# A change to a kernel

A Trainium2 kernel in Tile for eight cores. Each change is traced through the code before it is run; then its result is given, and at the end why.

## The inputs

From the reference program:

~~~python
kernel_name = 'mk_prb_d2_jaxref_r8_932597'
~~~

The reference program's inputs, by name, type and shape, before any split over the cores:

~~~text
L0_attn_x: bfloat16 [2, 1024, 512]
L0_attn_Wq: bfloat16 [512, 512]
L0_attn_bq: bfloat16 [512]
L0_attn_Wk: bfloat16 [512, 16]
L0_attn_bk: bfloat16 [16]
L0_attn_Wv: bfloat16 [512, 16]
L0_attn_bv: bfloat16 [16]
L0_attn_Wo: bfloat16 [512, 512]
L0_attn_bo: bfloat16 [512]
L0_ffn_w_gate_up: bfloat16 [2752, 512]
L0_ffn_w_down: bfloat16 [512, 1376]
L1_attn_Wq: bfloat16 [512, 512]
L1_attn_Wk: bfloat16 [512, 128]
L1_attn_Wv: bfloat16 [512, 128]
L1_attn_Wo: bfloat16 [512, 512]
L1_ffn_W_base: bfloat16 [512, 512]
L1_ffn_b_base: bfloat16 [512]
L1_ffn_W_router: bfloat16 [8, 512]
L1_ffn_lora_A: bfloat16 [8, 16, 512]
L1_ffn_lora_B: bfloat16 [8, 512, 16]
~~~

## The kernel

This version passes the check below. Parts that the changes do not touch are left out, as marked.

~~~python
import numpy as np
from concourse import bass, mybir
BF = mybir.dt.bfloat16
F32 = mybir.dt.float32
U32 = mybir.dt.uint32
ACT = mybir.ActivationFunctionType
OP = mybir.AluOpType
EPS = 1e-5
WGU = 4 * 344
WMI = 4 * 81
WDN = 12 * 64
WLB = 64
# ... lines 13 to 28 left out
def _rope_tables():
    inv = 1.0 / 10000.0 ** (np.arange(0, 16, 2, dtype=np.float32) / np.float32(16))
    ang = np.arange(1024, dtype=np.float32)[:, None] * inv[None, :].astype(np.float32)
    cos, sin = np.cos(ang).astype(np.float32), np.sin(ang).astype(np.float32)
# ... lines 33 to 54 left out
def kernel(tc, ins, outs):
    nc = tc.nc
    out = outs[0]
    groups = [list(range(8))]
    x = ins["L0_attn_x"][:].rearrange("b n d -> (b n) d")
    from contextlib import ExitStack
# ... lines 61 to 67 stand in the diff
        psM = es.enter_context(tc.psum_pool(name="psM", bufs=2))
        def T(name, shape, dt=BF):
            return pool.tile(list(shape), dt, name=name)
        rope_d = nc.inline_tensor(_rope_tables(), name="rope_tab")
        core_d = nc.inline_tensor(_core_table(), name="core_tab")
# ... lines 73 to 76 left out
        every_d = T("every_d", [128, 8, WDN])
        every_m = T("every_m", [128, 8, WMI + WLB])
# ... lines 79 to 81 left out
        cc = es.enter_context(
            tc.collective(
                replica_groups=groups,
                shared_outs=[every_kv0[:], every_g0[:], every_g1[:], every_d[:], every_m[:], every_kv1[:], every_yB[:], every_yA[:]],
# ... lines 86 to 89 left out
        def bcast(k, dst, src):
            cc.remote_dma_broadcast_einops(dst, src, remote_sem=sems[k], repeat="R p f -> S p R f")
            cc.wait_inc(sems[k], 16, acquire=[dst])
        ps = nc.sync.partition_id()
        offB = nc.sync.snap((ps + (ps & 4)) * 128)
        offA = nc.sync.snap(((ps & 4) * 2 + (7 - (ps & 3))) * 128)
        cB = nc.sync.snap(ps & 3)
        cA = nc.sync.snap(7 - (ps & 3))
        offs = [offB, offA]
        pv = nc.vector.partition_id()
# ... lines 100 to 105 stand in the diff
        def ld(name, shape, src, eng=None, dt=BF):
            t = T(name, shape, dt)
            (eng or nc.sync).dma_start(out=t[:], in_=src)
            return t
        def row(name, src, n, eng=None):
            return ld(name, [128, n], src[:].unsqueeze(0).to_broadcast([128, n]), eng)
        wk = ld("wk", [128, 4, 16], ins["L0_attn_Wk"][:].rearrange("(k p) n -> p k n", p=128), nc.scalar)
        bk = row("bk", ins["L0_attn_bk"], 16, nc.scalar)
        ctab = T("ctab", [128, 8], F32)
        nc.sync.dma_start(out=ctab[:], in_=core_d[bass.ds(ps, 1), :, :].rearrange("o p f -> p (o f)"))
# ... lines 116 to 129 left out
        bo = T("bo", [128, 512])
        wo0 = T("wo0", [128, 4, 512])
        wk1 = T("wk1", [128, 4, 128])
        wv1 = T("wv1", [128, 4, 128])
        rope = [T("ropeB", [128, 2, 128], F32), T("ropeA", [128, 2, 128], F32)]
        permf = T("permf", [128, 128], F32)
        wq1r = T("wq1r", [128, 4, 512])
        wo1 = T("wo1", [128, 4, 512])
        bb = T("bb", [128, 512])
        def late_loads():
# ... lines 140 to 143 left out
            for i in range(1, 4):
                nc.gpsimd.tensor_copy(wo0[0:1, i, 0:1], kvl0[0:1, 2, 0:1])
                nc.gpsimd.tensor_copy(wo1[32 * i : 32 * i + 1, 0, 0:1], kvl0[32 * i : 32 * i + 1, 2, 0:1])
            nc.gpsimd.tensor_copy(bb[0:1, 0:1], kvl0[0:1, 2, 0:1])
            nc.sync.dma_start(out=bo[:], in_=ins["L0_attn_bo"][:].unsqueeze(0).to_broadcast([128, 512]))
            wo0v = ins["L0_attn_Wo"][:].rearrange("(kb m a d) n -> a kb m d n", kb=2, m=8, a=2)
            for a in range(2):
                for kb in range(2):
                    nc.sync.dma_start(out=wo0[:, 2 * a + kb, :], in_=wo0v[a, kb])
# ... lines 153 to 156 left out
            for c, r in ((0, cB), (1, cA)):
                nc.sync.dma_start(out=rope[c][:], in_=rope_d[bass.ds(r, 1), :, :, :].rearrange("o p t n -> p (o t) n"))
            wo1v = ins["L1_attn_Wo"][:].rearrange("(i ph q) n -> i q ph n", i=4, ph=4)
            for i in range(4):
                nc.sync.dma_start(out=wo1[32 * i : 32 * i + 32, :, :], in_=wo1v[i])
            nc.sync.dma_start(out=bb[:], in_=ins["L1_ffn_b_base"][:].unsqueeze(0).to_broadcast([128, 512]))
        ident = T("ident", [128, 128])
        nc.gpsimd.memset(ident[:], 0.0)
# ... lines 165 to 174 stand in the diff
        warm = T("warm", [128, 512])
        nc.vector.memset(warm[:], 0.5)
        wps = psS3.tile([128, 1536], F32, name="s3")
        for n in range(12):
            nc.tensor.matmul(wps[:, 512 * (n % 3) : 512 * (n % 3) + 512], lhsT=inv[:], rhs=warm[:], start=True, stop=True)
# ... lines 180 to 184 left out
        iota8 = T("iota8", [128, 8], F32)
        for e in range(8):
            nc.gpsimd.memset(iota8[:, e : e + 1], float(e))
        kvs0 = T("kvs0", [128, KV0])
        nc.vector.memset(kvs0[:, 256:290], 1.0)
        wkr = T("wkr", [128, 4, 128])
        bkr = T("bkr", [128, 128])
        kv1s = [T("kv1sB", [128, KV1]), T("kv1sA", [128, KV1])]
        for c in range(2):
# ... lines 194 to 200 stand in the diff
            nc.vector.bn_aggr(mv[:], st[:])
            ve = work.tile([128, 1], F32, name="bnve")
# ... lines 203 to 217 stand in the diff
            for k in range(4):
                nc.tensor.matmul(kvp[:, c, 0:128], lhsT=wkr[:, k], rhs=xnT[:, k, c], start=(k == 0), stop=False)
            nc.tensor.matmul(kvp[:, c, 0:128], lhsT=bkr[:], rhs=inv[:], start=False, stop=True)
            nc.vector.tensor_copy(kvs0[:, 128 * c : 128 * c + 128], kvp[:, c, 0:128])
        def v0(c):
            for k in range(4):
                nc.tensor.matmul(kvp[:, c, 128:144], lhsT=xnT[:, k, c], rhs=wv[:, k], start=(k == 0), stop=False)
            nc.tensor.matmul(kvp[:, c, 128:144], lhsT=inv[:], rhs=bv[:], start=False, stop=True)
            nc.vector.tensor_copy(kvs0[:, 256 + 17 * c : 272 + 17 * c], kvp[:, c, 128:144])
        def q0_mm(c, qp, ct):
            for k in range(4):
                nc.tensor.matmul(qp[:, ct, :], lhsT=wq[:, k, 128 * ct : 128 * ct + 128], rhs=xnT[:, k, c], start=(k == 0), stop=False)
            nc.tensor.matmul(qp[:, ct, :], lhsT=bq[:, 128 * ct : 128 * ct + 128], rhs=inv[:], start=False, stop=True)
        def q0_ev(c, qp):
            for a in range(2):
                nc.vector.tensor_scalar(
                    out=Q0[c][:, a], in0=qp[:], scalar1=ctab[:, 6 + a : 7 + a], scalar2=None, op0=OP.mult
                )
        nc.gpsimd.tensor_copy(wkr[:].rearrange("p k (r d) -> p k r d", d=16), wk[:].unsqueeze(2).to_broadcast([128, 4, 8, 16]))
        nc.gpsimd.tensor_copy(bkr[:].rearrange("p (r d) -> p r d", d=16), bk[:].unsqueeze(1).to_broadcast([128, 8, 16]))
# ... lines 238 to 241 left out
        gps = psS3.tile([128, 3, 1024], BF, name="s3")
        def wt_gu(kk):
            tp = gps[:, kk, 0:688].rearrange("p (a b) -> p a b", a=2)
            for kl in range(2):
                k = 2 * kk + kl
                for t, sz in ((0, 128), (1, 128), (2, 88)):
                    nc.tensor.transpose(
                        tp[:, kl, 128 * t : 128 * t + sz], st_gu[0:sz, t, 128 * k : 128 * k + 128], ident[0:sz, 0:sz]
                    )
            nc.scalar.activation(wsend[:, 688 * kk : 688 * kk + 688], gps[:, kk, 0:688], ACT.Copy)
        def wt_m():
            tp = misc([128, 4, 82], BF)
            for k in range(4):
                nc.tensor.transpose(tp[:, k, 0:81], st_m[:, 128 * k : 128 * k + 128], ident[0:81, 0:81])
            nc.vector.tensor_copy(wsendm[:, 0:WMI].rearrange("p (k c) -> p k c", k=4), tp[:, :, 0:81])
        def wt_dn():
            box = {}
            def part(h):
                if h == 0:
                    box["tp"] = misc([128, 4, 3, 64], BF)
                tp = box["tp"]
                for r in (2 * h, 2 * h + 1):
                    for t, sz in ((0, 128), (1, 128), (2, 88)):
                        i0 = 344 * r + 128 * t
                        nc.tensor.transpose(tp[0:sz, r, t, :], st_dn[:, i0 : i0 + sz], ident[0:64, 0:64])
                if h == 1:
                    dst = wsendd[:].rearrange("p (r t c) -> p r t c", r=4, t=3)
                    nc.vector.tensor_scalar(out=dst[:, :, 0:2, :], in0=tp[:, :, 0:2, :], scalar1=0.5, scalar2=None, op0=OP.mult)
                    nc.vector.tensor_scalar(out=dst[0:88, :, 2, :], in0=tp[0:88, :, 2, :], scalar1=0.5, scalar2=None, op0=OP.mult)
                    bcast(8, every_d[:], wsendd[:])
            return [lambda: part(0), lambda: part(1)]
        def wt_lb():
            tp = misc([128, 64], BF)
# ... lines 275 to 295 stand in the diff
                return every_g0[:, R, 128 * t : 128 * t + sz]
            return every_g1[:, R, 344 * (k - 1) + 128 * t : 344 * (k - 1) + 128 * t + sz]
        def mi_w(k, c0, c1):
            return every_m[:, :, 81 * k + c0 : 81 * k + c1]
        hT = T("hT", [128, 12, 2, 128])
        def ffn_tile(idx):
            R, t = idx // 3, idx % 3
            sz = 88 if t == 2 else 128
            box = {}
            def mm(u):
                fp = box["fp"]
                for k in range(4):
                    nc.tensor.matmul(
                        fp[0:sz, u, :], lhsT=gu_w(R + 4 * u, t, sz, k), rhs=xnT[:, k].rearrange("p c n -> p (c n)"),
                        start=(k == 0), stop=(k == 3),
                    )
            def p0():
                box["fp"] = misc([128, 2, 256])
                mm(0)
                box["th"] = work.tile([128, 256], F32, name="th")
                nc.scalar.activation(box["th"][0:sz], box["fp"][0:sz, 0, :], ACT.Tanh, scale=0.5)
            def p1():
                mm(1)
                fp, th = box["fp"], box["th"]
                t1 = work.tile([128, 256], F32, name="t1")
                nc.vector.scalar_tensor_tensor(out=t1[0:sz], in0=th[0:sz], scalar=1.0, in1=fp[0:sz, 0, :], op0=OP.add, op1=OP.mult)
                nc.vector.tensor_tensor(
                    out=hT[0:sz, idx].rearrange("p c n -> p (c n)"), in0=t1[0:sz], in1=fp[0:sz, 1, :], op=OP.mult
                )
            return [p0, p1]
# ... lines 326 to 328 left out
        class Stream:
# ... lines 330 to 339 left out
            def add(self, u):
# ... lines 341 to 344 left out
            def emit(self):
                if not self.q:
                    return
                us, n, cap = self.q, self.cols, self.cap()
                self.q, self.cols = [], 0
                if cap == 1536:
                    s = psS3.tile([128, 1536], F32, name="s3")
                else:
                    s = psS2.tile([128, 1024], F32, name="s2")
                self.ncap += 1
                for _ in range(self.warm.get(self.slot, 0)):
                    nc.tensor.matmul(s[:, 0:512], lhsT=inv[:], rhs=warm[:], start=True, stop=True)
                o = 0
                for u in us:
                    i = u["i"]
                    nc.tensor.matmul(
                        s[:, o : o + u["cols"]], lhsT=u["k"]()[32 * i : 32 * i + 32, :], rhs=u["q"]()[32 * i : 32 * i + 32],
                        start=True, stop=True, tile_position=(32 * i, 0),
# ... lines 363 to 389 stand in the diff
                    self.fill.pop(0)[1]()
            def flush(self):
                us, p = self.lag.pop(0)
                for u in us:
                    for acc, sec, v in u["av"]:
                        t = acc.get()
                        acc["left"] -= 1
                        for n in range(u["cols"] // 128):
                            nc.tensor.matmul(
                                t[:, sec + u["h"] + n, :], lhsT=p[:, u["o"] + 128 * n : u["o"] + 128 * n + 128], rhs=v(u["i"], u["a"]),
                                start=(acc["first"] and n == 0), stop=(acc["left"] == 0 and n == u["cols"] // 128 - 1),
                                skip_group_check=True,
                            )
                        acc["first"] = False
                    for acc, sec, v in u["av"]:
                        for (lft, fn) in list(acc["ends"]):
                            if acc["left"] <= lft:
                                acc["ends"].remove((lft, fn))
                                fn(acc.get())
            def drain(self):
# ... lines 410 to 415 stand in the diff
            def __init__(self, left):
                super().__init__(left=left, first=True, ends=[], t=None)
            def get(self):
                if self["t"] is None:
                    self["t"] = psA.tile([128, 16, 17], F32, name="acc")
                return self["t"]
        st = Stream()
        def normalize(acc, dst, ni, ncol):
            nh = ni * ncol
            r = work.tile([128, 16], F32, name="rden")
            nc.vector.reciprocal(r[:, 0:nh], acc[:, :, 16])
            nc.vector.tensor_tensor(
                out=dst, in0=acc[:, :, 0:16].rearrange("p (i c) d -> p i c d", c=ncol),
                in1=r[:, 0:nh].rearrange("p (i c) -> p i c", c=ncol).unsqueeze(3).to_broadcast([128, ni, ncol, 16]), op=OP.mult,
            )
            nc.vector.tensor_tensor(out=okt[:, nphase[0], 0:nh], in0=acc[:, :, 16], in1=r[:, 0:nh], op=OP.max)
# ... lines 432 to 436 left out
        def phase0(c, a, on_end):
            acc = Acc(32)
# ... lines 439 to 441 left out
            acc["ends"].append((0, end))
            for t in range(4):
                src = kvs0[:] if t == 0 else kvl0[:, t - 1]
                for cc_ in range(2):
                    for i in range(4):
                        st.add({
                            "i": i, "a": a, "cols": 512, "h": 4 * i,
                            "k": lambda src=src, cc_=cc_: src[:, 128 * cc_ : 128 * cc_ + 128],
                            "q": lambda: Q0[c][:, a].rearrange("p c n -> p (c n)"),
                            "av": [(acc, 0, lambda i, a, src=src, cc_=cc_: src[:, 256 + 17 * cc_ : 273 + 17 * cc_])],
                        })
        xn1T = T("xn1T", [128, 4, 2, 128])
        x1 = [T("x1B", [128, 512], F32), T("x1A", [128, 512], F32)]
        Q1 = T("Q1", [128, 2, 2, 4, 128])
# ... lines 456 to 464 stand in the diff
                for ct in range(4):
                    nc.gpsimd.tensor_copy(wq1[:, k, ct].rearrange("p (g d) -> p g d", g=8), vq[:, k, ct])
        def z_begin(c):
            zt[c] = misc([128, 512])
# ... lines 469 to 582 stand in the diff
        QS = T("QS", [128, 3, 2, 4, 128])
        ev1 = every_kv1[:].rearrange("p c r f -> p (c r) f")
        def recv_cross(t):
            src = every_kv1[:, 0][:, bass.ds(partner[t], 1), :].rearrange("p o f -> p (o f)")
            nc.vector.tensor_copy(KVP[:, t - 1], src)
        def recv_sel(t):
            src = ev1[:, bass.ds(isel[t], 1), :].rearrange("p o f -> p (o f)")
            nc.vector.tensor_copy(KS[:, t - 1], src[:, 0:128])
            for a in range(2):
                m = ctab[:, t - 1 : t] if a else ctab[:, t + 2 : t + 3]
                nc.vector.tensor_scalar(out=VS[:, t - 1, a], in0=src[:, 128:264], scalar1=m, scalar2=None, op0=OP.mult)
        def recv_q(t):
            nc.vector.tensor_copy(
                QS[:, t - 1].rearrange("p a c n -> p (a c n)"),
                Q1[:, bass.ds(qsel[t], 1)].rearrange("p o a c n -> p (o a c n)"),
            )
# ... lines 599 to 602 left out
        def diagB(a):
            acc = Acc(4)
# ... lines 605 to 619 left out
        def phase1(ph, order, on_end):
# ... lines 621 to 623 left out
            acc = Acc(total)
            seq = [sec for pr in range(0, len(jobs), 2) for _ in range(4) for j in jobs[pr : pr + 2] for sec, _ in j[2]]
            lastB = max(n for n, v in enumerate(seq) if v == 0) + 1
            lastA = max(n for n, v in enumerate(seq) if v == 8) + 1
            def endB(t):
                u = work.tile([128, 8, 17], F32, name="accB")
                nc.vector.tensor_tensor(
                    out=u[:].rearrange("p (i c) d -> p i c d", c=2), in0=t[:, 0:8].rearrange("p (i c) d -> p i c d", c=2),
                    in1=pB[:, a].rearrange("p (i c) d -> p i c d", c=4)[:, :, 2 * ch : 2 * ch + 2, :], op=OP.add,
                )
                normalize(u[:], o1[0][:, ph].rearrange("p (i c d) -> p i c d", i=4, c=2), 4, 2)
                on_end(0, ph)
            def endA(t):
                normalize(t[:, 8:16], o1[1][:, ph].rearrange("p (i c d) -> p i c d", i=4, c=2), 4, 2)
                on_end(1, ph)
            acc["ends"] += [(total - lastB, endB), (total - lastA, endA)]
            for pr in range(0, len(jobs), 2):
                for i in range(4):
                    for ks, q, avs, diag in jobs[pr : pr + 2]:
                        st.add({
                            "i": i, "a": a, "cols": 256, "h": 2 * i, "mask": diag,
                            "k": lambda ks=ks: ks, "q": lambda q=q: q[:, a, 2 * ch : 2 * ch + 2].rearrange("p c n -> p (c n)"),
                            "av": [(acc, sec, v) for sec, v in avs],
                        })
        o1T = [T("o1TB", [128, 4, 128]), T("o1TA", [128, 4, 128])]
        ov = out[:].rearrange("b (k p) n -> b k p n", p=128)
        def o1_T(c, ph):
# ... lines 651 to 674 stand in the diff
                return
# ... lines 676 to 696 stand in the diff
                qbox["q"] = misc([128, 4, 128])
            q0_mm(1, qbox["q"], 2 * h)
            q0_mm(1, qbox["q"], 2 * h + 1)
            if h == 1:
# ... lines 701 to 744 stand in the diff
                phase0(c, a, on_end0)
# ... lines 746 to 766 stand in the diff
        st.drain()
~~~

## The check

Each version is built for the chip and then run in the instruction-level simulator with its race detector on. The run must end, and the outputs must be finite and agree with the reference within bounds. A version can fail by a data race, a semaphore race, a deadlock, NaN or inf, wrong values, a read of memory that it has not written, or a refusal by the build. The simulator fills memory that was never written with NaN and refuses most reads of bytes that still belong to an earlier tile. Tile gives a tile its slot at its first write; tiles of one tag take their slots in the order in which the code first writes them, while other ready work may be reordered; a deadlock over slots is found when the kernel is built.

## Change 1, to the kernel above

~~~diff
--- before.py
+++ after.py
@@ -61,7 +61,7 @@
     with ExitStack() as es:
         pool = es.enter_context(tc.sbuf_pool(name="main", bufs=1))
         work = es.enter_context(tc.sbuf_pool(name="work", bufs=2))
-        ppool = es.enter_context(tc.sbuf_pool(name="probs", bufs=5))
+        ppool = es.enter_context(tc.sbuf_pool(name="probs", bufs=4))
         psS3 = es.enter_context(tc.psum_pool(name="psS3", bufs=1))
         psS2 = es.enter_context(tc.psum_pool(name="psS2", bufs=1))
         psA = es.enter_context(tc.psum_pool(name="psA", bufs=1))
@@ -100,6 +100,7 @@
         partner = [None] + [nc.vector.snap((pv & 4) + ((pv + t) & 3)) for t in range(1, 4)]
         isel = [None] + [nc.vector.snap(partner[t] + (8 - (((pv & 3) + t) & 4) * 2)) for t in range(1, 4)]
         qsel = [None] + [nc.vector.snap(1 - ((((pv & 3) + t) & 4) >> 2)) for t in range(1, 4)]
+        es.enter_context(tc.manual_schedule())
         xs = [T("xB", [128, 512]), T("xA", [128, 512])]
         for c in range(2):
             nc.sync.dma_start(out=xs[c][:], in_=x[bass.ds(offs[c], 128), :])
@@ -165,10 +166,11 @@
         nc.gpsimd.affine_select(
             out=ident[:], in_=ident[:], pattern=[[-1, 128]], compare_op=OP.not_equal, fill=1.0, base=0, channel_multiplier=1
         )
-        tri = T("tri", [128, 128])
-        nc.gpsimd.memset(tri[:], 1.0)
+        tri = T("tri", [128, 512])
+        nc.gpsimd.memset(tri[:], 0.0)
         nc.gpsimd.affine_select(
-            out=tri[:], in_=tri[:], pattern=[[1, 128]], compare_op=OP.is_ge, fill=0.0, base=0, channel_multiplier=-1
+            out=tri[:].rearrange("p (c n) -> p c n", n=128), in_=tri[:].rearrange("p (c n) -> p c n", n=128),
+            pattern=[[0, 4], [1, 128]], compare_op=OP.is_ge, fill=-1.0e30, base=0, channel_multiplier=-1,
         )
         inv = T("inv", [128, 128])
         nc.vector.memset(inv[:], 1.0 / 128.0)
@@ -194,7 +196,7 @@
             nc.gpsimd.memset(kv1s[c][:, 128:264], 1.0)
         def misc(shape, dt=F32):
             return psM.tile(shape, dt, name="misc")
-        def layernorm(src, dst):
+        def ln_stats(src):
             st = work.tile([128, 6], F32, name="bnst")
             nc.vector.bn_stats(st[:], src)
             mv = work.tile([128, 2], F32, name="bnmv")
@@ -203,15 +205,17 @@
             nc.vector.tensor_scalar(out=ve[:], in0=mv[:, 1:2], scalar1=EPS, scalar2=None, op0=OP.add)
             rs = work.tile([128, 1], F32, name="bnrs")
             nc.gpsimd.tensor_tensor(out=rs[:], in0=ve[:], in1=mhalf[:], op=OP.pow)
-            nc.vector.tensor_scalar(out=dst, in0=src, scalar1=mv[:, 0:1], scalar2=rs[:, 0:1], op0=OP.subtract, op1=OP.mult)
-        xnT = T("xnT", [128, 4, 2, 128])
-        def ln_T(src, dstT, c):
+            return mv, rs
+        def ln_apply(src, mr):
             xn = work.tile([128, 512], BF, name="xn")
-            layernorm(src, xn[:])
-            tp = misc([128, 4, 128], BF)
+            nc.vector.tensor_scalar(
+                out=xn[:], in0=src, scalar1=mr[0][:, 0:1], scalar2=mr[1][:, 0:1], op0=OP.subtract, op1=OP.mult
+            )
+            return xn
+        def ln_T(xn, tp):
             for k in range(4):
                 nc.tensor.transpose(tp[:, k, :], xn[:, 128 * k : 128 * k + 128], ident[:])
-            nc.vector.tensor_copy(dstT[:, :, c, :], tp[:])
+        xnT = T("xnT", [128, 4, 2, 128])
         Q0 = [T("Q0B", [128, 2, 4, 128]), T("Q0A", [128, 2, 4, 128])]
         kvp = psS2.tile([128, 2, 512], F32, name="s2")
         def k0(c):
@@ -275,21 +279,29 @@
             nc.tensor.transpose(tp[:], st_lb[:].rearrange("p e r -> p (e r)"), ident[0:64, 0:64])
             nc.vector.tensor_copy(wsendm[:, WMI : WMI + WLB], tp[:])
             bcast(9, every_m[:], wsendm[:])
+        mrB = ln_stats(xs[0][:])
+        mrA = ln_stats(xs[1][:])
+        xnB = ln_apply(xs[0][:], mrB)
+        xnA = ln_apply(xs[1][:], mrA)
         wt_gu(0)
         bcast(1, every_g0[:], wsend[:, 0:344])
-        wt_gu(1)
-        ln_T(xs[0][:], xnT, 0)
+        tps = [misc([128, 4, 128], BF) for _ in range(2)]
+        ln_T(xnB, tps[0])
+        nc.vector.tensor_copy(xnT[:, :, 0, :], tps[0][:])
+        ln_T(xnA, tps[1])
+        nc.vector.tensor_copy(xnT[:, :, 1, :], tps[1][:])
         k0(0)
-        ln_T(xs[1][:], xnT, 1)
+        qpB = psA.tile([128, 4, 128], F32, name="acc")
+        for ct in range(4):
+            q0_mm(0, qpB, ct)
+        nc.scalar.activation(Q0[0][:, 0, 0:2], qpB[:, 0:2], ACT.Copy, scale=ctab[:, 6:7])
         k0(1)
         v0(0)
         v0(1)
         bcast(0, every_kv0[:], kvs0[:])
-        qpB = psA.tile([128, 4, 128], F32, name="acc")
-        for ct in range(4):
-            q0_mm(0, qpB, ct)
-        nc.scalar.activation(Q0[0][:, 0], qpB[:], ACT.Copy, scale=ctab[:, 6:7])
+        nc.vector.tensor_scalar(out=Q0[0][:, 0, 2:4], in0=qpB[:, 2:4], scalar1=ctab[:, 6:7], scalar2=None, op0=OP.mult)
         nc.vector.tensor_scalar(out=Q0[0][:, 1], in0=qpB[:], scalar1=ctab[:, 7:8], scalar2=None, op0=OP.mult)
+        wt_gu(1)
         bcast(7, every_g1[:], wsend[:, 344:1376])
         def gu_w(R, t, sz, k):
             if k == 0:
@@ -363,27 +375,28 @@
                     )
                     u["o"] = o
                     o += u["cols"]
-                p = ppool.tile([128, 1536], BF, name="p")
-                nc.scalar.activation(p[:, 0:n], s[:, 0:n], ACT.Exp, scale=0.25)
                 o = 0
                 while o < len(us):
                     if us[o].get("mask"):
                         e = o
-                        while e < len(us) and us[e].get("mask"):
+                        while e < len(us) and us[e].get("mask") and us[e]["o"] // 512 == us[o]["o"] // 512:
                             e += 1
                         a0, a1 = us[o]["o"], us[e - 1]["o"] + us[e - 1]["cols"]
-                        v = p[:, a0:a1].rearrange("p (c n) -> p c n", n=128)
-                        nc.vector.tensor_tensor(
-                            out=v, in0=v, in1=tri[:].unsqueeze(1).to_broadcast([128, (a1 - a0) // 128, 128]), op=OP.mult
+                        nc.tensor.matmul(
+                            s[:, a0:a1], lhsT=ident[:], rhs=tri[:, 0 : a1 - a0], start=False, stop=True, skip_group_check=True
                         )
                         o = e
                     else:
                         o += 1
+                p = ppool.tile([128, 1536], BF, name="p")
+                nc.scalar.activation(p[:, 0:n], s[:, 0:n], ACT.Exp, scale=0.25)
                 self.lag.append((us, p))
                 if len(self.lag) > 2:
                     self.flush()
                 self.run_fill()
                 self.slot += 1
+            def later(self, k, f):
+                self.fill.append((self.slot + k, f))
             def run_fill(self):
                 self.fill.sort(key=lambda e: e[0])
                 while self.fill and self.fill[0][0] <= self.slot:
@@ -410,6 +423,8 @@
                 self.emit()
                 while self.lag:
                     self.flush()
+                    self.slot += 1
+                    self.run_fill()
                 while self.fill:
                     self.fill.pop(0)[1]()
         class Acc(dict):
@@ -456,9 +471,8 @@
         wq1 = T("wq1", [128, 4, 4, 128])
         perm = T("perm", [128, 128])
         zt = [None, None]
-        xbo = T("xbo", [128, 512], F32)
         def prep_w1():
-            nc.gpsimd.tensor_tensor(out=xbo[:], in0=xs[0][:], in1=bo[:], op=OP.add)
+            nc.gpsimd.tensor_tensor(out=x1[0][:], in0=xs[0][:], in1=bo[:], op=OP.add)
             nc.gpsimd.tensor_copy(perm[:], permf[:])
             vq = wq1r[:].rearrange("p k (g c d) -> p k c g d", g=8, c=4)
             for k in range(4):
@@ -469,114 +483,143 @@
             if c == 1:
                 nc.tensor.matmul(zt[c][:], lhsT=ident[:], rhs=xs[c][:], start=True, stop=False)
                 nc.tensor.matmul(zt[c][:], lhsT=inv[:], rhs=bo[:], start=False, stop=False)
-        def z_down(c, r):
-            for k in range(3 * r, 3 * r + 3):
+        def z_down(c, k0_, k1_):
+            for k in range(k0_, k1_):
                 sz = 88 if k % 3 == 2 else 128
                 nc.tensor.matmul(
-                    zt[c][:], lhsT=hT[0:sz, k, c], rhs=every_d[0:sz, :, 64 * k : 64 * k + 64], start=(c == 0 and k == 0), stop=False
+                    zt[c][:], lhsT=hT[0:sz, k, c], rhs=every_d[0:sz, :, 64 * k : 64 * k + 64],
+                    start=(c == 0 and k == 0), stop=False,
                 )
-        def z_wo(c, a):
+        oTs = {}
+        def z_T(c, a):
             tp = misc([128, 2, 128], BF)
             for k in range(2):
                 nc.tensor.transpose(tp[:, k, :], o0[c][:, 256 * a + 128 * k : 256 * a + 128 * k + 128], ident[:])
-            oT = work.tile([128, 2, 128], BF, name="oT")
-            nc.vector.tensor_copy(oT[:], tp[:])
+            oTs[c, a] = T(f"oT{c}{a}", [128, 2, 128])
+            nc.vector.tensor_copy(oTs[c, a][:], tp[:])
+        def z_wo(c, a):
             for k in range(2):
-                nc.tensor.matmul(zt[c][:], lhsT=oT[:, k], rhs=wo0[:, 2 * a + k], start=False, stop=(a == 1 and k == 1))
-        def post0_x(c, act):
+                nc.tensor.matmul(zt[c][:], lhsT=oTs[c, a][:, k], rhs=wo0[:, 2 * a + k], start=False, stop=(a == 1 and k == 1))
+        xn1 = {}
+        def post0_ln(c):
+            if c == 0:
+                nc.vector.tensor_tensor(out=x1[c][:], in0=zt[c][:], in1=x1[c][:], op=OP.add)
+                src = x1[c]
+            else:
+                src = zt[c]
+            mr = ln_stats(src[:])
+            xn1[c] = ln_apply(src[:], mr)
+        def post0_T(c):
+            tp = misc([128, 4, 128], BF)
+            ln_T(xn1[c], tp)
+            nc.vector.tensor_copy(xn1T[:, :, c, :], tp[:])
+        def rope_begin(pa, c, n, act, name):
+            cos = rope[c][:, 0:1, :].to_broadcast([128, n, 128])
+            raw = work.tile([128, n, 128], BF, name="raw" + name)
             if act:
-                ln_T(zt[c][:], xn1T, c)
-                nc.scalar.activation(x1[c][:], zt[c][:], ACT.Copy)
+                nc.scalar.activation(raw[:], pa, ACT.Copy)
             else:
-                nc.vector.tensor_tensor(out=x1[c][:], in0=zt[c][:], in1=xbo[:], op=OP.add)
-                ln_T(x1[c][:], xn1T, c)
-        def evict(dst, src, act):
-            if act:
-                nc.scalar.activation(dst, src, ACT.Copy)
-            else:
-                nc.vector.tensor_copy(dst, src)
-        def rope_apply(dst, pa, c, n, act):
-            cos = rope[c][:, 0:1, :].to_broadcast([128, n, 128])
+                nc.vector.tensor_copy(raw[:], pa)
+            t1 = work.tile([128, n, 128], BF, name="t1" + name)
+            nc.vector.tensor_tensor(out=t1[:], in0=pa, in1=cos, op=OP.mult)
+            return raw, t1
+        def rope_end(dst, raw, t1, c, n, name):
             sin = rope[c][:, 1:2, :].to_broadcast([128, n, 128])
-            raw = work.tile([128, n, 128], BF, name="rraw")
-            evict(raw[:], pa, act)
-            t1 = work.tile([128, n, 128], BF, name="rt1")
-            nc.vector.tensor_tensor(out=t1[:], in0=pa, in1=cos, op=OP.mult)
             sw = misc([128, n, 128])
             nc.tensor.matmul(sw[:], lhsT=perm[:], rhs=raw[:], start=True, stop=True)
-            t2 = work.tile([128, n, 128], BF, name="rt2")
+            t2 = work.tile([128, n, 128], BF, name="t2" + name)
             nc.vector.tensor_tensor(out=t2[:], in0=sw[:], in1=sin, op=OP.mult)
             nc.vector.tensor_tensor(out=dst, in0=t1[:], in1=t2[:], op=OP.add)
-        def post0_kv(c, act=False):
+        bx = {}
+        def post0_kv0(c, act=False):
             kp = misc([128, 2, 128])
             for k in range(4):
                 nc.tensor.matmul(kp[:, 0, :], lhsT=wk1[:, k], rhs=xn1T[:, k, c], start=(k == 0), stop=(k == 3))
             for k in range(4):
                 nc.tensor.matmul(kp[:, 1, :], lhsT=xn1T[:, k, c], rhs=wv1[:, k], start=(k == 0), stop=(k == 3))
+            bx["k", c] = rope_begin(kp[:, 0:1, :], c, 1, act, "k")
             nc.vector.tensor_copy(
                 kv1s[c][:, 128:264].rearrange("p (g d) -> p g d", d=17)[:, :, 0:16], kp[:, 1].rearrange("p (g d) -> p g d", d=16)
             )
-            rope_apply(kv1s[c][:, 0:128].unsqueeze(1), kp[:, 0:1, :], c, 1, act)
+        def post0_kv1(c):
+            rope_end(kv1s[c][:, 0:128].unsqueeze(1), *bx["k", c], c, 1, "k")
             bcast(2 + c, every_kv1[:, c], kv1s[c][:])
-        def post0_q(c, h, act=False):
+        def post0_q0(c, h, act=False):
             qp = misc([128, 2, 128])
             for cl in range(2):
                 for k in range(4):
                     nc.tensor.matmul(qp[:, cl, :], lhsT=wq1[:, k, 2 * h + cl], rhs=xn1T[:, k, c], start=(k == 0), stop=(k == 3))
-            q = work.tile([128, 2, 128], BF, name="q1")
-            rope_apply(q[:], qp[:], c, 2, act)
+            bx["q", c, h] = rope_begin(qp[:], c, 2, act, f"q{h}")
+        def post0_q1(c, h):
+            q = work.tile([128, 2, 128], BF, name=f"q1{h}")
+            rope_end(q[:], *bx["q", c, h], c, 2, f"q{h}")
             for a in range(2):
                 nc.vector.tensor_scalar(
                     out=Q1[:, c, a, 2 * h : 2 * h + 2], in0=q[:], scalar1=ctab[:, 6 + a : 7 + a], scalar2=None, op0=OP.mult
                 )
-        z1 = [T("z1B", [128, 512], F32), T("z1A", [128, 512], F32)]
+        def post0_x1(c):
+            if c == 1:
+                nc.scalar.activation(x1[c][:], zt[c][:], ACT.Copy)
+            nc.gpsimd.tensor_tensor(out=x1[c][:], in0=x1[c][:], in1=bb[:], op=OP.add)
         loraA = T("loraA", [128, 4, 8, 16])
         def prep_lora():
             for k in range(4):
                 nc.gpsimd.tensor_copy(loraA[:, k], mi_w(k, 64, 80))
         def ffn1(c):
-            lp = misc([128, 8])
-            for k in range(4):
-                nc.tensor.matmul(lp[:], lhsT=xn1T[:, k, c], rhs=mi_w(k, 80, 81).rearrange("p r o -> p (r o)"), start=(k == 0), stop=(k == 3))
-            lg = work.tile([128, 8], F32, name="lg")
-            nc.vector.tensor_copy(lg[:], lp[:])
-            m8 = work.tile([128, 8], F32, name="m8")
-            i8 = work.tile([128, 8], U32, name="i8")
-            nc.vector.max_with_indices(m8[:], i8[:], lg[:])
-            fi = work.tile([128, 2], F32, name="fi")
-            nc.vector.tensor_copy(fi[:], i8[:, 0:2])
-            dl = work.tile([128, 1], F32, name="dl")
-            nc.vector.tensor_tensor(out=dl[:], in0=m8[:, 1:2], in1=m8[:, 0:1], op=OP.subtract)
-            ee = work.tile([128, 1], F32, name="ee")
-            nc.scalar.activation(ee[:], dl[:], ACT.Exp)
-            den = work.tile([128, 1], F32, name="den")
-            nc.vector.tensor_scalar(out=den[:], in0=ee[:], scalar1=1.0, scalar2=0.5, op0=OP.add, op1=OP.mult)
-            w0 = work.tile([128, 1], F32, name="w0")
-            nc.vector.reciprocal(w0[:], den[:])
-            w1 = work.tile([128, 1], F32, name="w1")
-            nc.vector.tensor_tensor(out=w1[:], in0=w0[:], in1=ee[:], op=OP.mult)
-            s0 = work.tile([128, 8], F32, name="s0")
-            nc.vector.tensor_scalar(out=s0[:], in0=iota8[:], scalar1=fi[:, 0:1], scalar2=w0[:, 0:1], op0=OP.is_equal, op1=OP.mult)
-            s1 = work.tile([128, 8], F32, name="s1")
-            nc.vector.tensor_scalar(out=s1[:], in0=iota8[:], scalar1=fi[:, 1:2], scalar2=w1[:, 0:1], op0=OP.is_equal, op1=OP.mult)
-            we = work.tile([128, 8], BF, name="we")
-            nc.vector.tensor_tensor(out=we[:], in0=s0[:], in1=s1[:], op=OP.add)
-            wr = work.tile([128, 8, 16], BF, name="wr")
-            nc.vector.tensor_copy(wr[:], we[:].unsqueeze(2).to_broadcast([128, 8, 16]))
-            hp = misc([128, 2, 128])
-            nc.tensor.matmul(hp[:, 0, :], lhsT=wr[:].rearrange("p e r -> p (e r)"), rhs=ident[:], start=True, stop=True)
-            wT = work.tile([128, 128], F32, name="wT")
-            nc.vector.tensor_copy(wT[:], hp[:, 0, :])
-            for k in range(4):
-                nc.tensor.matmul(hp[:, 1, :], lhsT=loraA[:, k].rearrange("p e r -> p (e r)"), rhs=xn1T[:, k, c], start=(k == 0), stop=(k == 3))
-            hs = work.tile([128, 128], BF, name="hs")
-            nc.vector.tensor_tensor(out=hs[:], in0=hp[:, 1, :], in1=wT[:], op=OP.mult)
-            z = misc([128, 512])
-            for k in range(4):
-                nc.tensor.matmul(z[:], lhsT=xn1T[:, k, c], rhs=mi_w(k, 0, 64), start=(k == 0), stop=False)
-            nc.tensor.matmul(z[:], lhsT=inv[:], rhs=bb[:], start=False, stop=False)
-            nc.tensor.matmul(z[:], lhsT=hs[:], rhs=every_m[:, :, WMI : WMI + WLB], start=False, stop=True)
-            nc.vector.tensor_tensor(out=z1[c][:], in0=z[:], in1=x1[c][:], op=OP.add)
+            bxf = {}
+            def s0():
+                lp = misc([128, 8])
+                for k in range(4):
+                    nc.tensor.matmul(lp[:], lhsT=xn1T[:, k, c], rhs=mi_w(k, 80, 81).rearrange("p r o -> p (r o)"), start=(k == 0), stop=(k == 3))
+                lg = work.tile([128, 8], F32, name="lg")
+                nc.vector.tensor_copy(lg[:], lp[:])
+                m8 = work.tile([128, 8], F32, name="m8")
+                i8 = work.tile([128, 8], U32, name="i8")
+                nc.vector.max_with_indices(m8[:], i8[:], lg[:])
+                fi = work.tile([128, 2], F32, name="fi")
+                nc.vector.tensor_copy(fi[:], i8[:, 0:2])
+                dl = work.tile([128, 1], F32, name="dl")
+                nc.vector.tensor_tensor(out=dl[:], in0=m8[:, 1:2], in1=m8[:, 0:1], op=OP.subtract)
+                ee = work.tile([128, 1], F32, name="ee")
+                nc.scalar.activation(ee[:], dl[:], ACT.Exp)
+                bxf["fi"], bxf["ee"] = fi, ee
+            def s1():
+                fi, ee = bxf["fi"], bxf["ee"]
+                den = work.tile([128, 1], F32, name="den")
+                nc.vector.tensor_scalar(out=den[:], in0=ee[:], scalar1=1.0, scalar2=0.5, op0=OP.add, op1=OP.mult)
+                w0 = work.tile([128, 1], F32, name="w0")
+                nc.vector.reciprocal(w0[:], den[:])
+                w1 = work.tile([128, 1], F32, name="w1")
+                nc.vector.tensor_tensor(out=w1[:], in0=w0[:], in1=ee[:], op=OP.mult)
+                s0_ = work.tile([128, 8], F32, name="s0")
+                nc.vector.tensor_scalar(out=s0_[:], in0=iota8[:], scalar1=fi[:, 0:1], scalar2=w0[:, 0:1], op0=OP.is_equal, op1=OP.mult)
+                s1_ = work.tile([128, 8], F32, name="s1")
+                nc.vector.tensor_scalar(out=s1_[:], in0=iota8[:], scalar1=fi[:, 1:2], scalar2=w1[:, 0:1], op0=OP.is_equal, op1=OP.mult)
+                we = work.tile([128, 8], BF, name="we")
+                nc.vector.tensor_tensor(out=we[:], in0=s0_[:], in1=s1_[:], op=OP.add)
+                wr = work.tile([128, 8, 16], BF, name="wr")
+                nc.vector.tensor_copy(wr[:], we[:].unsqueeze(2).to_broadcast([128, 8, 16]))
+                bxf["wr"] = wr
+            def s2():
+                hp = misc([128, 2, 128])
+                nc.tensor.matmul(hp[:, 0, :], lhsT=bxf["wr"][:].rearrange("p e r -> p (e r)"), rhs=ident[:], start=True, stop=True)
+                for k in range(4):
+                    nc.tensor.matmul(hp[:, 1, :], lhsT=loraA[:, k].rearrange("p e r -> p (e r)"), rhs=xn1T[:, k, c], start=(k == 0), stop=(k == 3))
+                wT = work.tile([128, 128], F32, name="wT")
+                nc.vector.tensor_copy(wT[:], hp[:, 0, :])
+                hs = work.tile([128, 128], BF, name="hs")
+                nc.vector.tensor_tensor(out=hs[:], in0=hp[:, 1, :], in1=wT[:], op=OP.mult)
+                bxf["hs"] = hs
+            def s3(k0_, k1_):
+                if k0_ == 0:
+                    bxf["z"] = misc([128, 512])
+                z = bxf["z"]
+                for k in range(k0_, k1_):
+                    nc.tensor.matmul(z[:], lhsT=xn1T[:, k, c], rhs=mi_w(k, 0, 64), start=(k == 0), stop=False)
+                if k1_ == 4:
+                    nc.tensor.matmul(z[:], lhsT=bxf["hs"][:], rhs=every_m[:, :, WMI : WMI + WLB], start=False, stop=True)
+                    nc.vector.tensor_tensor(out=x1[c][:], in0=z[:], in1=x1[c][:], op=OP.add)
+            return [s0, s1, s2, lambda: s3(0, 2), lambda: s3(2, 4)]
         KVP = T("KVP", [128, 3, KV1])
         KS = T("KS", [128, 3, 128])
         VS = T("VS", [128, 3, 2, 136])
@@ -651,24 +694,19 @@
             tp = misc([128, 128], BF)
             nc.tensor.transpose(tp[:], o1[c][:, ph], ident[:])
             nc.vector.tensor_copy(o1T[c][:, ph], tp[:])
-        def wo1_mm(z, c, ph, n0, n1):
-            nc.tensor.matmul(z[:, n0:n1], lhsT=o1T[c][:, ph], rhs=wo1[:, ph, n0:n1], start=(ph == 0), stop=(ph == 3), skip_group_check=True)
         zl = [None, None]
         def z1_pre(c):
             zl[c] = misc([128, 512])
-            for h in range(1 if c == 0 else 2):
-                n0, n1 = (0, 512) if c == 0 else (256 * h, 256 * h + 256)
-                for ph in range(3):
-                    nc.tensor.matmul(
-                        zl[c][:, n0:n1], lhsT=o1T[c][:, ph], rhs=wo1[:, ph, n0:n1],
-                        start=(ph == 0 and h == 0), stop=False, skip_group_check=True,
-                    )
+            for ph in range(3):
+                nc.tensor.matmul(
+                    zl[c][:], lhsT=o1T[c][:, ph], rhs=wo1[:, ph], start=(ph == 0), stop=False, skip_group_check=True,
+                )
         def post1(c):
             z = zl[c]
             if c == 0:
                 nc.tensor.matmul(z[:], lhsT=o1T[c][:, 3], rhs=wo1[:, 3], start=False, stop=True, skip_group_check=True)
                 y = work.tile([128, 512], BF, name="yB")
-                nc.vector.tensor_tensor(out=y[:], in0=z[:], in1=z1[c][:], op=OP.add)
+                nc.vector.tensor_tensor(out=y[:], in0=z[:], in1=x1[c][:], op=OP.add)
                 bcast(4, every_yB[:], y[:])
                 for b in range(2):
                     nc.sync.dma_start(out=ov[b, 0:4].rearrange("k p n -> p k n"), in_=every_yB[:, 4 * b : 4 * b + 4])
@@ -676,21 +714,24 @@
             for h in range(2):
                 n0, n1 = 256 * h, 256 * h + 256
                 nc.tensor.matmul(z[:, n0:n1], lhsT=o1T[c][:, 3], rhs=wo1[:, 3, n0:n1], start=False, stop=(h == 1), skip_group_check=True)
+            for h in range(2):
+                n0, n1 = 256 * h, 256 * h + 256
                 y = work.tile([128, 256], BF, name="yA")
-                nc.vector.tensor_tensor(out=y[:], in0=z[:, n0:n1], in1=z1[c][:, n0:n1], op=OP.add)
+                nc.vector.tensor_tensor(out=y[:], in0=z[:, n0:n1], in1=x1[c][:, n0:n1], op=OP.add)
                 bcast(5 + h, every_yA[:, h], y[:])
+            for h in range(2):
+                n0, n1 = 256 * h, 256 * h + 256
                 for r in range(8):
                     eng = nc.sync if r % 2 == 0 else nc.scalar
                     eng.dma_start(out=ov[r // 4, 7 - r % 4][:, n0:n1], in_=every_yA[:, h, r])
         def at(n, f):
             st.fill.append((n, f))
+        def seq(n, fs, step=1):
+            for m, f in enumerate(fs):
+                at(n + m * step, f)
         for t in range(1, 4):
             at(1, lambda t=t: recv_kv0(t))
         at(1, late_loads)
-        n = 6
-        for f in wt_dn() + [wt_m, wt_lb]:
-            at(n, f)
-            n += 1
         qbox = {}
         def q0A(h):
             if h == 0:
@@ -701,44 +742,61 @@
                 q0_ev(1, qbox["q"])
         at(2, lambda: q0A(0))
         at(3, lambda: q0A(1))
-        at(8, prep_w1)
-        n = 8
+        seq(4, wt_dn() + [wt_m, wt_lb])
+        F0 = 8
         for idx in range(12):
-            for f in ffn_tile(idx):
-                at(n, f)
-                n += 1
-        at(n, lambda: z_begin(0))
-        for r in range(4):
-            at(n + r, lambda r=r: z_down(0, r))
-        n += 4
-        at(n, lambda: z_wo(0, 0))
-        at(n + 1, lambda: z_wo(0, 1))
-        at(n + 1, lambda: post0_x(0, False))
-        at(n + 2, lambda: post0_kv(0))
-        at(n + 3, lambda: post0_q(0, 0))
-        at(n + 4, lambda: post0_q(0, 1))
-        at(n + 4, prep_lora)
-        n += 5
-        at(n, lambda: z_begin(1))
-        for r in range(4):
-            at(n + r, lambda r=r: z_down(1, r))
-        at(n + 4, lambda: z_wo(1, 0))
+            seq(F0 + 2 * idx, ffn_tile(idx))
+        at(14, prep_w1)
+        at(26, prep_lora)
+        Z0 = F0 + 24
+        at(Z0, lambda: z_begin(0))
+        for r in range(6):
+            at(Z0 + r, lambda r=r: z_down(0, 2 * r, 2 * r + 2))
+        at(Z0 + 2, lambda: z_T(0, 0))
+        at(Z0 + 3, lambda: z_T(0, 1))
+        at(Z0 + 6, lambda: z_wo(0, 0))
+        at(Z0 + 7, lambda: z_wo(0, 1))
+        at(Z0 + 7, lambda: post0_ln(0))
+        at(Z0 + 7, lambda: post0_x1(0))
+        at(Z0 + 8, lambda: z_begin(1))
+        at(Z0 + 9, lambda: z_down(1, 0, 2))
+        at(Z0 + 10, lambda: post0_T(0))
+        at(Z0 + 10, lambda: z_down(1, 2, 3))
+        at(Z0 + 11, lambda: post0_kv0(0))
+        at(Z0 + 12, lambda: post0_q0(0, 0))
+        at(Z0 + 12, lambda: post0_kv1(0))
+        at(Z0 + 13, lambda: post0_q0(0, 1))
+        at(Z0 + 13, lambda: post0_q1(0, 0))
+        at(Z0 + 14, lambda: z_down(1, 3, 5))
+        at(Z0 + 14, lambda: post0_q1(0, 1))
+        at(Z0 + 14, lambda: z_T(1, 0))
+        at(Z0 + 15, lambda: z_down(1, 5, 7))
+        at(Z0 + 16, lambda: z_down(1, 7, 9))
+        at(Z0 + 17, lambda: z_down(1, 9, 11))
+        at(Z0 + 18, lambda: z_down(1, 11, 12))
+        at(Z0 + 18, lambda: z_wo(1, 0))
         def on_end0(c, a):
             if (c, a) == (1, 1):
-                z_wo(1, 1)
-                post0_x(1, True)
-                post0_q(1, 0, True)
-                post0_q(1, 1, True)
-                post0_kv(1, True)
-                for t in range(1, 4):
-                    recv_cross(t)
-                for t in range(1, 4):
-                    recv_q(t)
-                for t in range(1, 4):
-                    recv_sel(t)
+                z_T(1, 1)
+                def c1():
+                    z_wo(1, 1)
+                    post0_ln(1)
+                    post0_x1(1)
+                def c2():
+                    post0_T(1)
+                    post0_q0(1, 0, True)
+                    post0_q0(1, 1, True)
+                    post0_q1(1, 0)
+                    post0_q1(1, 1)
+                    post0_kv0(1, True)
+                    post0_kv1(1)
+                    for t in range(1, 4):
+                        recv_cross(t)
+                st.later(1, c1)
+                st.later(3, c2)
         for n in range(8):
             st.warm[n] = 1
-        for n in range(54, 90):
+        for n in (40, 41, 42):
             st.warm[n] = 1
         for c in range(2):
             for a in range(2):
@@ -746,21 +804,39 @@
         diagB(0)
         diagB(1)
         st.emit()
+        st.slot += 1
+        st.run_fill()
         while st.lag:
             st.flush()
         def on_end1(c, ph):
-            o1_T(c, ph)
-            if (c, ph) == (0, 2):
-                z1_pre(0)
-            if ph == 3:
-                post1(c)
-                if c == 0:
-                    z1_pre(1)
+            def t0():
+                o1_T(c, ph)
+            def t1():
+                if (c, ph) == (0, 2):
+                    z1_pre(0)
+                if ph == 3:
+                    post1(c)
+                    if c == 0:
+                        z1_pre(1)
+            if (c, ph) == (1, 3):
+                while st.fill:
+                    st.fill.pop(0)[1]()
+                t0()
+                t1()
+            else:
+                st.later(1, t0)
+                st.later(2, t1)
         base = st.slot
-        at(base + 3, lambda: ffn1(0))
-        at(base + 7, lambda: ffn1(1))
+        for t in range(1, 4):
+            at(base, lambda t=t: recv_q(t))
+        for t in range(1, 4):
+            at(base + 2, lambda t=t: recv_sel(t))
+        seq(base + 4, ffn1(0))
+        seq(base + 10, ffn1(1))
         A1 = [("own",)] + [("cross", t) for t in (1, 2, 3)]
         V1 = [("var", t) for t in (1, 2, 3)]
+        for n in range(base, base + 40):
+            st.warm[n] = 1
         for ph in range(3):
             phase1(ph, A1 + [("diagA",)] + V1, on_end1)
         phase1(3, V1 + A1 + [("diagA",)], on_end1)
~~~

### Trace

1. Hunks in order.
 - `probs` bufs 5→4. `manual_schedule()` is entered.
 - `tri` becomes [128,512], additive: 0 kept, -1e30 elsewhere.
 - LayerNorm is split into `ln_stats`, `ln_apply`, `ln_T` (tags `bnmv`, `bnrs`, `xn`, `misc`).
 - Prologue reordered: two `misc` tiles in `tps`, `Q0[0]` split over ScalarE and VectorE, `wt_gu(1)` later.
 - `emit`: the mask becomes a matmul into the score PSUM tile (`s3`/`s2`) before Exp. `later` is added; `drain` advances the slot.
 - `xbo` and `z1` disappear into `x1`; four `oT` tiles; rope split in two; `ffn1` in five parts.
 - `z1_pre` runs at full width; `post1` reads `x1`.
 - Schedule numbers, `on_end0`, `on_end1`, warm slots and the slots of `recv_cross`, `recv_q` and `recv_sel` change.

2. Space. `probs` loses 3072 bytes per partition, `xbo` 2048, `z1` 4096. `tri` gains 768, the `oT` tiles 4·512, and the rope tags split into small bf16 tiles. Growth is small against what leaves, so no sum is needed.

3. Prologue `misc` slots, two in all. `tps` takes both; `ln_T(xnB, tps[0])` is followed by its copy, then the same for A, so both are released before `q0A(0)`. `bnmv`, `bnrs` and `xn` have two live copies each with `bufs=2`. `qpB` is read in three pieces, together covering `Q0[0]` fully: a=0 chunks 0:2 on ScalarE and 2:4 on VectorE, a=1 whole. Closed by those three lines.

4. `misc` around zt. Z0 = 8+24 = 32. `zt[0]` lives over slots 32–39; `z_T(0,0)` at 34 and `z_T(0,1)` at 35 each take the other slot and free it with their copy. `zt[1]` starts at 40, after `post0_ln(0)` has read `zt[0]` at 39. From 42 to 46, the other slot goes to `post0_T`, `kp`, `qp`, `sw`, `qp`, `sw`, `sw`, `z_T(1,0)`. Each is fully read in the function that allocates it, `rope_begin` making both reads of `pa`. No two others are live together, so no slot cycle shows.

5. Does `c2` come before its consumers? A phase0 call has 4·2·4 = 32 units of 512 columns, so 128 in all. Assuming caps alternate 3 and 2 units (`cap` is left out), the last goes out in slot 50 and flushes in slot 52. `later(1,c1)` lands on 53, `later(3,c2)` on 55. If the diagB calls give 8 units (their bodies are left out), `st.emit()` leaves slot 55, `st.slot += 1` gives 56, and `run_fill` runs `c2`. With the other phase of alternation, c2 is due at 56 and still runs. `recv_cross` and `Q1[:,1]` therefore precede phase1.

6. `recv_sel` at base+2 against the first `var` unit. A1 gives four jobs, then diagA, then var1. Taken in pairs over i, units 0–15 are own and cross jobs, 16 is diagA, 17 is var1. With capacities 6,4,6 or 4,6,4 units of 256 columns, unit 17 goes out at base+3. The fill of base+2 runs before that, so KS and VS are written by then; QS comes at base.

7. `x1` reuse. `x1[0]` gets x+bo at slot 14, zt at 39, then bb after the LayerNorm reads, then z in `s3`. `x1[1]` gets the ScalarE copy of zt, then bb. The old sum z1 = z + bb + x1 is preserved. `late_loads` fills bo and bb at slot 1. Closed.

8. The mask: `tri` keeps 0 where n − p ≥ 0, and `ident` passes it unchanged. Exp(0.25·(−1e30)) is 0, so no NaN. Shapes: a run within one bank is at most 512 columns, `tri[:, 0 : a1 - a0]` fits, and both operands are bf16 in SBUF.

9. Does the mask add to the score? It runs with `start=False`, after the loop over all `us`. Each score matmul has `start=True`. The Trainium skill's PSUM page states that such a matmul clears written-bits over the whole 2 KiB bank for the quadrants written, and that a later matmul without it overwrites where the bit is clear. The score output spans all 128 partitions, hence all four quadrants.

10. diagB: if its units are 512 columns (body left out), each has its own bank, its bits stay set, and the mask adds. The 256-column units of phase1 sit two to a bank.

11. Phases 0–2, order `A1 + [("diagA",)] + V1`: if jobs follow the order one to one (lines 621–623 are left out), the third pair is (diagA, var1). Units 16..23 are diagA,var1 for i=0..3. Slots hold even numbers of units, so diagA0 is at an o that is a multiple of 512 and var1_0 at o+256 in the same bank. diagA0's matmul sets bits 0:256 of that bank; var1_0's `start=True` clears the whole bank and sets only 256:512. The mask matmul on 0:256 then finds clear bits and overwrites: the score becomes 0 or −1e30. Middle trip i=1 and last i=3 repeat this.

12. Phase 3, order `V1 + A1 + [diagA]`: the last pair is (cross3, diagA), so diagA is the second unit of its bank, its bits survive and the mask adds. Only three of four phases lose their scores.

13. Effect: the causal pattern stays, but the diagonal block of the A rows weighs each allowed key by exp(0) instead of exp(score/4). The values are finite. The block is one of several for the row, behind Wo and a residual; the size against the bounds cannot be formed from printed lines.

14. Tail: `zl[0]` is held from phase 2 to `post1(0)`, after `ffn1(1)` ends at base+14. For (1,3) any pending fills run before `post1(1)`, and `post1(0)` with `z1_pre(1)` has run by then. Order holds.

15. Forecast: ordering and slots look sound. The first fault expected is step 11, the same on every schedule: finite wrong attention in layer 1's A half. Whether it exceeds the bounds is the remaining doubt.

Verdict before the run: it gives wrong values (chance of passing: 32 in 100).

### Result

The version passed the check.

## Why change 1 passed

A near version was refused by the build:

~~~text
ValueError: Not enough space for pool "probs" with 15 kb per partition, max_allocated=0 in MemoryType.SB. There was 13.8125 kb per partition left
Pool allocated at kernel.py:79
~~~

From that version to this one:

~~~diff
--- before.py
+++ after.py
@@ -62,5 +62,5 @@
         pool = es.enter_context(tc.sbuf_pool(name="main", bufs=1))
         work = es.enter_context(tc.sbuf_pool(name="work", bufs=2))
-        ppool = es.enter_context(tc.sbuf_pool(name="probs", bufs=5))
+        ppool = es.enter_context(tc.sbuf_pool(name="probs", bufs=4))
         psS3 = es.enter_context(tc.psum_pool(name="psS3", bufs=1))
         psS2 = es.enter_context(tc.psum_pool(name="psS2", bufs=1))
@@ -472,7 +472,6 @@
         perm = T("perm", [128, 128])
         zt = [None, None]
-        xbo = T("xbo", [128, 512], F32)
         def prep_w1():
-            nc.gpsimd.tensor_tensor(out=xbo[:], in0=xs[0][:], in1=bo[:], op=OP.add)
+            nc.gpsimd.tensor_tensor(out=x1[0][:], in0=xs[0][:], in1=bo[:], op=OP.add)
             nc.gpsimd.tensor_copy(perm[:], permf[:])
             vq = wq1r[:].rearrange("p k (g c d) -> p k c g d", g=8, c=4)
@@ -505,5 +504,5 @@
         def post0_ln(c):
             if c == 0:
-                nc.vector.tensor_tensor(out=x1[c][:], in0=zt[c][:], in1=xbo[:], op=OP.add)
+                nc.vector.tensor_tensor(out=x1[c][:], in0=zt[c][:], in1=x1[c][:], op=OP.add)
                 src = x1[c]
             else:
@@ -562,7 +561,5 @@
             if c == 1:
                 nc.scalar.activation(x1[c][:], zt[c][:], ACT.Copy)
-            nc.gpsimd.tensor_tensor(out=x1b[c][:], in0=x1[c][:], in1=bb[:], op=OP.add)
-        x1b = [T("x1bB", [128, 512], F32), T("x1bA", [128, 512], F32)]
-        z1 = [T("z1B", [128, 512], F32), T("z1A", [128, 512], F32)]
+            nc.gpsimd.tensor_tensor(out=x1[c][:], in0=x1[c][:], in1=bb[:], op=OP.add)
         loraA = T("loraA", [128, 4, 8, 16])
         def prep_lora():
@@ -622,5 +619,5 @@
                 if k1_ == 4:
                     nc.tensor.matmul(z[:], lhsT=bxf["hs"][:], rhs=every_m[:, :, WMI : WMI + WLB], start=False, stop=True)
-                    nc.vector.tensor_tensor(out=z1[c][:], in0=z[:], in1=x1b[c][:], op=OP.add)
+                    nc.vector.tensor_tensor(out=x1[c][:], in0=z[:], in1=x1[c][:], op=OP.add)
             return [s0, s1, s2, lambda: s3(0, 2), lambda: s3(2, 4)]
         KVP = T("KVP", [128, 3, KV1])
@@ -710,5 +707,5 @@
                 nc.tensor.matmul(z[:], lhsT=o1T[c][:, 3], rhs=wo1[:, 3], start=False, stop=True, skip_group_check=True)
                 y = work.tile([128, 512], BF, name="yB")
-                nc.vector.tensor_tensor(out=y[:], in0=z[:], in1=z1[c][:], op=OP.add)
+                nc.vector.tensor_tensor(out=y[:], in0=z[:], in1=x1[c][:], op=OP.add)
                 bcast(4, every_yB[:], y[:])
                 for b in range(2):
@@ -721,5 +718,5 @@
                 n0, n1 = 256 * h, 256 * h + 256
                 y = work.tile([128, 256], BF, name="yA")
-                nc.vector.tensor_tensor(out=y[:], in0=z[:, n0:n1], in1=z1[c][:, n0:n1], op=OP.add)
+                nc.vector.tensor_tensor(out=y[:], in0=z[:, n0:n1], in1=x1[c][:, n0:n1], op=OP.add)
                 bcast(5 + h, every_yA[:, h], y[:])
             for h in range(2):
~~~

The run shows where it could break: SBUF space. The message says pool "probs" needs 15 kb per partition with 13.8125 kb left. That is five bufs of [128, 1536] bf16, 3072 bytes each, 1216 bytes too many.

The change adds bytes. `tri` gains 768. The four `T(f"oT{c}{a}", ...)` take 2048, against 1024 for the old double-buffered `oT`. The rope tags split by name grow from 4096 to 9728 over two bufs. The sum is +7424; the near version also held `x1b`, 4096 more, and kept `xbo`, `z1` and five bufs.

The passing version drops `xbo` (2048), `z1` (4096) and one buf (3072): 9216 freed, so it needs 1792 bytes less than the kernel that already built.

Sharing `x1` stays right by order. `x1[0]` holds x plus `bo`, then the residual that `post0_ln` reads, then `bb` in `post0_x1`, registered after it in the same slot; for c == 1 `post0_ln` reads `zt`. `s3` adds z in place before `post1` reads. The fit rests on the message and this count, the values on the code and the passed run. Why the mask matmul stays within bounds is not pinned.

The trace in hindsight. Step 11 led to the forecast. Its rule, from the Trainium skill, is that a `start=True` matmul clears the whole bank's bits, so the mask's `start=False` matmul would overwrite the first unit. Step 13 then admitted that the size of the effect "cannot be formed", yet step 15 forecast wrong values. The check compares within bounds, so that jump was unsupported. The run shows only that any error stays inside them; whether diagA's scores are really overwritten is not shown. The passing version has those very lines, and a simulator pass does not settle them for a chip.

Step 2 was also false: "Growth is small" hid 5632 bytes in the rope tags, for example `name="raw" + name` and `name=f"q1{h}"`. Multiplying each new tag by `bufs=2`, adding the growth of `tri` and `oT`, and setting the sum against `xbo`, `z1` and the probs buf would have shown a net saving of 1792 bytes. Step 7's ordering of `x1` holds.

To carry over. When a change splits one work tag into several names, multiply every new tag by its bufs and set the sum against the tiles removed; and do not forecast wrong values from an overwritten PSUM term whose size against the bounds is unknown.
